# A change to a kernel

A Trainium2 kernel in Tile. Each change is traced through the code before it is run; then its result is given, and at the end why.

## The inputs

The reference program's inputs, by name, type and shape:

~~~text
L0_attn_hidden_states: float32 [16, 512, 256]
L0_attn_W_in: float32 [256, 1024]
L0_attn_conv_w: float32 [4, 512]
L0_attn_conv_b: float32 [512]
L0_attn_W_x: float32 [512, 48]
L0_attn_W_dt: float32 [16, 512]
L0_attn_b_dt: float32 [512]
L0_attn_A_log: float32 [512, 16]
L0_attn_D: float32 [512]
L0_attn_W_out: float32 [512, 256]
L0_ffn_w_gate: float32 [704, 256]
L0_ffn_w_up: float32 [704, 256]
L0_ffn_w_down: float32 [256, 704]
L1_attn_Wq: float32 [256, 256]
L1_attn_bq: float32 [256]
L1_attn_Wk: float32 [256, 256]
L1_attn_bk: float32 [256]
L1_attn_Wv: float32 [256, 256]
L1_attn_bv: float32 [256]
L1_attn_Wo: float32 [256, 256]
L1_attn_bo: float32 [256]
L1_ffn_base_w: float32 [256, 256]
L1_ffn_base_b: float32 [256]
L1_ffn_lora_A: float32 [256, 8]
L1_ffn_lora_B: float32 [8, 8, 256]
L1_ffn_router_w: float32 [8, 256]
L1_ffn_router_b: float32 [8]
~~~

## The kernel

This version passes the check below. Parts that the changes do not touch are left out, as marked.

~~~python
import itertools
from contextlib import ExitStack
import concourse.bass as bass
import concourse.tile as tile
from concourse import mybir
from concourse._compat import with_exitstack
from concourse.masks import make_identity
F32 = mybir.dt.float32
BF16 = mybir.dt.bfloat16
AF = mybir.ActivationFunctionType
ALU = mybir.AluOpType
AX = mybir.AxisListType
PSUM = bass.MemoryType.PSUM
P = 128
NB, SEQ, D = 16, 512, 256
NC4 = SEQ // P
KD = D // P
# ... lines 18 to 21 left out
NDC = DI // P
NS = 16
DTR = 16
DCONV = 4
NH, HD = 16, 16
NE, NR = 8, 8
NX = NE * NR + 1
# ... lines 29 to 62 left out
):
    nc = tc.nc
    const = ctx.enter_context(tc.tile_pool(name="const", bufs=1))
    ident = const.tile([P, P], F32, name="ident")
# ... lines 67 to 69 left out
    eps = const.tile([P, 1], F32, name="eps")
    nc.gpsimd.memset(eps, EPS)
    xs = []
# ... lines 73 to 82 left out
    def store_x(b):
        nc.sync.dma_start(out=out[b].rearrange("(c p) d -> p c d", p=P), in_=xs[b])
    def layernorm(b):
        x = xs[b]
        st = lnp.tile([P, NC4, 6], F32, name="st", tag="st")
        mv = lnp.tile([P, NC4, 2], F32, name="mv", tag="mv")
        for c in range(NC4):
            nc.vector.bn_stats(out=st[:, c, :], in_=x[:, c, :])
            nc.vector.bn_aggr(out=mv[:, c, :], in_=st[:, c, :])
        sd = lnp.tile([P, NC4], F32, name="sd", tag="sd")
        nc.scalar.activation(sd, mv[:, :, 1], AF.Sqrt, bias=eps)
        rs = lnp.tile([P, NC4], F32, name="rs", tag="rs")
        nc.vector.reciprocal(rs, sd)
        xh = lnp.tile([P, NC4, D], F32, name="xh", tag="xh")
        for c in range(NC4):
            nc.vector.tensor_scalar(
                xh[:, c, :], x[:, c, :], mv[:, c, 0:1], rs[:, c : c + 1],
                op0=ALU.subtract, op1=ALU.mult,
            )
        return xh
    def transpose_seq(xh, dst, psum_pool, tag, order=lambda ins: ins):
        for k in range(KD):
            pt = psum_pool.tile([P, SEQ], F32, name="pt", tag=tag)
            for c in range(NC4):
                order(nc.tensor.transpose(
# ... lines 108 to 113 stand in the diff
        s3 = src.rearrange("p (n k) -> p n k", k=BLK)
        d3 = dst.rearrange("p (n k) -> p n k", k=BLK)
        ns = pool.tile([P, nb], F32, name="ns", tag="q_ns")
        nc.vector.tensor_reduce(
            ns, s3, axis=AX.X, op=ALU.max, apply_absolute_value=True
        )
        nc.vector.tensor_scalar(ns, ns, -1.0 / 6.0, -1e-12, op0=ALU.mult, op1=ALU.min)
        ri = pool.tile([P, nb], F32, name="ri", tag="q_ri")
        nc.vector.reciprocal(ri, ns)
# ... lines 123 to 125 left out
        nc.vector.tensor_tensor(
            v3, s3, ri.unsqueeze(2).to_broadcast([P, nb, BLK]), op=ALU.mult
        )
        c = pool.tile([P, n], F32, name="c", tag="q_c")
        nc.scalar.activation(c, v, AF.Abs, scale=BIG)
        yield
        nc.vector.scalar_tensor_tensor(v, c, 1.5 * BIG, v, op0=ALU.max, op1=ALU.add)
        nc.vector.scalar_tensor_tensor(v, c, 1.5 * BIG, v, op0=ALU.max, op1=ALU.subtract)
        nc.vector.tensor_tensor(
            d3, v3, ns.unsqueeze(2).to_broadcast([P, nb, BLK]), op=ALU.mult
# ... lines 136 to 142 left out
    def ffn_phase(weights, src, dst, prepare=None, raws=(), keep=()):
        wgT, wuT, wdT = weights
        HF = DFF // 2
        with tc.tile_pool(name="f", bufs=2) as fp, tc.tile_pool(
            name="f_ps", bufs=2, space=PSUM
        ) as ps:
            xTs, hs, hqs = {}, {}, {}
# ... lines 150 to 173 left out
            def turn_up(q, dst):
                n = DFF // P
                for k in range(KD):
                    pt = ps.tile([P, 4, P], F32, name="pt", tag="tr")
# ... lines 178 to 184 left out
                pt = ps.tile([P, 4, P], F32, name="pt", tag="tr")
# ... lines 186 to 194 left out
            def turn_down(q, dst):
# ... lines 196 to 202 left out
                for f in range(KF):
                    pt = ps.tile([P, 4, P], F32, name="pt", tag="tr")
# ... lines 205 to 213 left out
            def make_x(b, xh=None):
                if xh is None:
                    xh = layernorm(b)
                xq = fp.tile([P, NC4, D], F32, name="xq", tag="xq")
                yield from quantise(
                    fp, xh.rearrange("p c d -> p (c d)"),
# ... lines 220 to 222 left out
                xT = fp.tile([P, KD, SEQ], F32, name="xT", tag="xT")
                transpose_seq(xq, xT, ps, "tr")
                xTs[b] = xT
            def make_h(b, pair, j):
                xT, h = xTs[b], hs[b, pair]
                c = pair * 2 + j
                for half in range(2):
                    h0 = j * DFF + half * HF
                    f0 = half * HF + (64 if j == 0 else 0)
                    g = ps.tile([P, HF], F32, name="g", tag="g")
                    u = ps.tile([P, HF], F32, name="u", tag="u")
                    for dst, w in ((g, wgT), (u, wuT)):
                        for k in range(KD):
                            nc.tensor.matmul(
                                dst, lhsT=xT[:, k, c * P : (c + 1) * P],
# ... lines 238 to 244 stand in the diff
                hq = fp.tile([P, 2 * DFF], F32, name="hq", tag="hq")
                hqs[b, pair] = hq
                yield from quantise(fp, h, hq, 2 * DFF)
            def make_o(b, pair, j):
                hq = hqs[b, pair]
                n = DFF // P
                f0 = j * (n + 1) * P
                hT = fp.tile([P, n, P], F32, name="hT", tag="hT")
                pt = ps.tile([P, 4, P], F32, name="pt", tag="tr")
                for f in range(4):
                    nc.tensor.transpose(
                        pt[:, f, :], hq[:, f0 + f * P : f0 + (f + 1) * P], ident
                    )
                nc.scalar.copy(hT[:, :4, :], pt)
                pt = ps.tile([P, 4, P], F32, name="pt", tag="tr")
                nc.tensor.transpose(pt[:, 0, :], hq[:, f0 + 4 * P : f0 + n * P], ident)
                if j == 0:
                    nc.tensor.transpose(pt[:, 1, :], hq[:, n * P : (n + 1) * P], ident)
                    rest = fp.tile([P, P], F32, name="rest", tag="rest")
                    nc.scalar.copy(rest, pt[:, 1, :])
                    open_o[b, pair] = [rest]
                nc.scalar.copy(hT[:, 4, :], pt[:, 0, :])
                o = ps.tile([P, D], F32, name="o", tag="o")
                for f in range(n):
                    last = nc.tensor.matmul(
# ... lines 270 to 281 left out
                for j, o in enumerate(os):
                    xc = xs[b][:, pair * 2 + j, :]
# ... lines 284 to 287 left out
            if raws:
# ... lines 289 to 296 left out
                first = make_x(0)
# ... lines 298 to 303 left out
            else:
                first = make_x(0, xs[0])
# ... lines 306 to 310 left out
            ahead = iter(())
            for n in range(len(units) + 2):
                H = units[n] if n < len(units) else None
                Q = units[n - 1] if 0 <= n - 1 < len(units) else None
                O = units[n - 2] if n >= 2 else None
                if H and H[1] == 0:
                    if H[0] + 3 < NB:
                        load_x(H[0] + 3, src and src[H[0] + 3])
                    ahead = make_x(H[0] + 1) if H[0] + 1 < NB else iter(())
# ... lines 320 to 343 left out
    def mamba_weights(mw):
# ... lines 345 to 393 left out
        with tc.tile_pool(name="mt", bufs=1) as mt:
            ct = mt.tile([P, NDC, DCONV], F32, name="ct")
# ... lines 396 to 404 left out
        for i in range(2):
            w["xp"].append(mw.tile([P, SEQ], F32, name=f"xp{i}"))
        w["xT"] = mw.tile([P, KD, SEQ], F32, name="xT")
        return w
    def mamba_phase(w, src, dst):
        with tc.tile_pool(name="m1", bufs=1) as m1, tc.tile_pool(
            name="m2", bufs=2
        ) as m2, tc.tile_pool(name="m_da", bufs=1, space=PSUM) as ps_da, tc.tile_pool(
            name="m_h", bufs=1, space=PSUM
        ) as ps_h, tc.tile_pool(name="m_y", bufs=1, space=PSUM) as ps_y, tc.tile_pool(
            name="m_ps", bufs=1, space=PSUM
        ) as ps, tc.tile_pool(name="m_d", bufs=2, space=bass.MemoryType.DRAM) as md:
# ... lines 417 to 443 left out
            spare = [y0, h0[:, 0, :], h0[:, 1, :]]
            turns = 0
            def mm():
# ... lines 447 to 450 left out
                return ps.tile([P, SEQ], F32, name="p", tag="mm")
# ... lines 452 to 470 left out
            def stats(b):
                st = m1.tile([P, NC4, 6], F32, name="st", tag="st", bufs=2)
                mv = m1.tile([P, NC4, 2], F32, name="mv", tag="mv", bufs=3)
# ... lines 474 to 482 left out
            def norm_scale(b):
                mv = norms[b]
                r, v, g, nm = (
# ... lines 486 to 503 left out
            def normalise(b, c0):
                r, nm = norms[b]
# ... lines 506 to 511 left out
            def prepare(b):
# ... lines 513 to 515 left out
                def turn(k):
                    p = mm()
                    for c in range(NC4):
                        tc.keep_in_program_order(nc.tensor.transpose(
                            p[:, c * P : (c + 1) * P], xh[:, c, k * P : (k + 1) * P], ident
                        ))
                    return p
# ... lines 523 to 539 left out
                def to_xp(c, p):
# ... lines 541 to 544 left out
                    xc = md.tile([4, 32, SEQ], F32, name="xc", tag="xc", bufs=4)
# ... lines 546 to 552 left out
                def to_u(c, p):
                    act(
                        us[c // 2][:, c % 2, :], p, AF.Identity,
                        bias=w["cb"][:, c : c + 1],
                    )
                xT = w["xT"]
                if b:
                    xh = xns.pop(b)
# ... lines 561 to 640 left out
                scale = norm_scale(b + 1)
# ... lines 642 to 702 left out
            def accumulate(b, c, k, g):
                if k == 0:
                    ys.append(ps_y.tile([P, SEQ], F32, name="y", tag="y"))
# ... lines 706 to 744 left out
            for t in range(STEPS * NB):
                b, c, k = where(t)
                s = t % STEPS
                if s == 0:
                    ahead = prepare(b + 1) if b + 1 < NB else close()
# ... lines 750 to 770 left out
                C = rows[b, k][:, :, 1, :]
# ... lines 772 to 785 left out
            finish_mult(*done.pop())
            for half in range(2):
                for _ in out_half(NB - 1, half):
                    pass
    def lora_weights(wpool):
        W = D + NE + NR
        wx = wpool.tile([P, KD, W], F32, name="lw_x")
        nc.sync.dma_start(
            out=wx[:, :, :D], in_=base_wT.rearrange("(k p) f -> p k f", p=P)
        )
        nc.sync.dma_start(
            out=wx[:, :, D : D + NE], in_=router_wT.rearrange("(k p) f -> p k f", p=P)
        )
        nc.sync.dma_start(
            out=wx[:, :, D + NE :], in_=lora_A.rearrange("(k p) f -> p k f", p=P)
        )
        nc.vector.tensor_scalar(wx[:, :, :D], wx[:, :, :D], 0.5, None, op0=ALU.mult)
        lb = wpool.tile([NX, D], F32, name="lw_B")
        nc.sync.dma_start(out=lb[: NE * NR, :], in_=lora_B.rearrange("e r d -> (e r) d"))
        nc.sync.dma_start(out=lb[NE * NR :, :], in_=base_b.unsqueeze(0))
        nc.vector.tensor_scalar(
            lb[NE * NR :, :], lb[NE * NR :, :], 0.5, None, op0=ALU.mult
        )
        br = wpool.tile([P, NE + NR], F32, name="lw_br")
# ... lines 810 to 940 stand in the diff
        HV = HD + 1
        VW = NH * HV + 16
        EOFF = (0, 512, 1024, 896)
        EW = 1280
        PEAK = (((3, 0),), ((2, 0),), ((1, 0), (0, 2 * P)))
        WEIGH = ((0,), (1,), (2, 3))
        wp, qs, ks, mxs, vas, qms, const, pools = {}, [], [], [], [], {}, {}, {}
        def constants(aw):
            for name, w in (("q", Wq), ("k", Wk), ("v", Wv), ("o", Wo)):
                t = aw.tile([P, KD, D], F32, name=f"w{name}")
                nc.sync.dma_start(out=t, in_=w.rearrange("(k p) f -> p k f", p=P))
                wp[name] = t
            bvb = aw.tile([P, D], F32, name="bvb")
            nc.sync.dma_start(out=bvb, in_=bv.unsqueeze(0).to_broadcast([P, D]))
            bob = aw.tile([P, D], F32, name="bob")
            nc.sync.dma_start(out=bob, in_=bo.unsqueeze(0).to_broadcast([P, D]))
            yield
            bq_t = aw.tile([P, KD], F32, name="bq_t")
            nc.sync.dma_start(out=bq_t, in_=bq.rearrange("(k p) -> p k", p=P))
            nc.vector.tensor_scalar(bq_t, bq_t, 0.25, None, op0=ALU.mult)
            bk_t = aw.tile([P, KD], F32, name="bk_t")
            nc.sync.dma_start(out=bk_t, in_=bk.rearrange("(k p) -> p k", p=P))
            prow = aw.tile([P, 1], F32, name="prow")
            nc.gpsimd.iota(
                prow, pattern=[[0, 1]], base=0, channel_multiplier=1,
# ... lines 966 to 989 left out
            for i in range(2):
                for j in range(NJ):
# ... lines 992 to 997 left out
                    nc.vector.tensor_scalar(
                        k, pos, slope[:, j : j + 1], neg_m, op0=ALU.mult, op1=ALU.add
                    )
                    ks.append(k)
                    yield
            id16 = aw.tile([P, P], BF16, name="id16")
            nc.vector.tensor_copy(id16, ident)
            mask = aw.tile([P, 2 * P], BF16, name="mask")
            nc.vector.memset(mask, 0.0)
            for i in range(2):
                square = mask[:, i * P : (i + 1) * P]
                nc.gpsimd.affine_select(
                    out=square, in_=square, compare_op=ALU.is_ge,
                    fill=MASKED, base=0, pattern=[[-1, P]], channel_multiplier=1,
                )
            mask_k = aw.tile([P, 2, P], BF16, name="mask_k")
            nc.vector.memset(mask_k, 0.0)
            for i in range(2):
                nc.gpsimd.affine_select(
                    out=mask_k[:, i, :], in_=mask_k[:, i, :], compare_op=ALU.is_ge,
                    fill=MASKED, base=0, pattern=[[1, P]], channel_multiplier=-1,
                )
            yield
            for r in range(3):
                if r < 2:
                    mx = aw.tile([P, NC4, 4, 32], F32, name=f"mx{r}")
# ... lines 1024 to 1031 stand in the diff
            )
        def at(b, j):
            return (b % 2) * NJ + j
        def matmul(out, **kw):
            tc.keep_in_program_order(nc.tensor.matmul(out, **kw))
        def transpose(out, in_):
            tc.keep_in_program_order(nc.tensor.transpose(out, in_, ident))
        def project(b):
            x = xs[b]
            ap, ps = pools["sbuf"], pools["psum"]
            st = ap.tile([P, NC4, 6], F32, name="st", tag="st")
            mv = ap.tile([P, NC4, 2], F32, name="mv", tag="mv")
            for c in range(NC4):
                nc.vector.bn_stats(out=st[:, c, :], in_=x[:, c, :])
                nc.vector.bn_aggr(out=mv[:, c, :], in_=st[:, c, :])
            v = ap.tile([P, NC4], F32, name="v", tag="v")
            g = ap.tile([P, NC4], F32, name="g", tag="g")
            rs = ap.tile([P, NC4], F32, name="rs", tag="rs")
            nc.vector.tensor_scalar(v, mv[:, :, 1], EPS, None, op0=ALU.add)
            with tc.issue_after(const["exp"].ins):
                nc.scalar.activation(rs, v, AF.Ln)
            nc.scalar.activation(rs, rs, AF.Exp, scale=-0.5)
            for _ in range(2):
                nc.vector.tensor_tensor(g, rs, v, op=ALU.mult)
                nc.vector.scalar_tensor_tensor(
                    g, g, -0.5, rs, op0=ALU.mult, op1=ALU.mult
                )
                nc.vector.scalar_tensor_tensor(
                    rs, g, 1.5, rs, op0=ALU.add, op1=ALU.mult
                )
            xh = ap.tile([P, NC4, D], F32, name="xh", tag="xh", bufs=1)
            for c in range(NC4):
                nc.vector.tensor_scalar(
                    xh[:, c, :], x[:, c, :], mv[:, c, 0:1], rs[:, c : c + 1],
                    op0=ALU.subtract, op1=ALU.mult,
                )
            yield 0, False
            xT = ap.tile([P, KD, SEQ], F32, name="xT", tag="xT", bufs=1)
            for k in range(KD):
                p = ps.tile([P, SEQ], F32, name="p", tag="mm")
                for c in range(NC4):
                    transpose(
                        p[:, c * P : (c + 1) * P], xh[:, c, k * P : (k + 1) * P]
# ... lines 1075 to 1095 stand in the diff
                            rhs=xT[:, k, :], start=(k == 0), stop=(k == KD - 1),
# ... lines 1097 to 1105 stand in the diff
                        )
                    else:
                        nc.vector.tensor_scalar(
                            r, p, bk_t[:, m : m + 1], None, op0=ALU.add
                        )
                    for h in range(8):
                        i, j = h % 4, 2 * m + h // 4
                        nc.sync.dma_start(
                            out=ring[at(b, j)][32 * i : 32 * i + HD, :],
                            in_=r[HD * h : HD * (h + 1), :],
# ... lines 1116 to 1122 stand in the diff
                        matmul(
                            p[:, c, :], lhsT=xT[:, k, t * P : (t + 1) * P],
                            rhs=wp["v"][:, k, :], start=(k == 0), stop=(k == KD - 1),
# ... lines 1126 to 1134 stand in the diff
                    p.rearrange("p c (h e) -> p c h e", e=HD),
                    bvb.rearrange("p (h e) -> p h e", e=HD).unsqueeze(1).to_broadcast(
                        [P, 2, NH, HD]
                    ),
                    op=ALU.add,
                )
                xc = x[:, 2 * half : 2 * half + 2, :]
                with tc.issue_after(values.ins):
                    nc.vector.tensor_tensor(
                        xc, xc, bob.unsqueeze(1).to_broadcast([P, 2, D]), op=ALU.add
                    )
                yield 3, False
        def peak_score(b, j, part, pair, s):
            q, k = qs[at(b, j)], ks[at(b, j)]
# ... lines 1149 to 1160 left out
        def peak_max(b, j, part, pair, s):
            mx = mxs[(b * NJ + j) % 2]
# ... lines 1163 to 1173 left out
        def peak_rows(b, j):
            mx = mxs[(b * NJ + j) % 2]
            ap, ps = pools["sbuf"], pools["psum"]
# ... lines 1177 to 1214 left out
        def apply(b, j, eT, o):
            va = vas[b % 3]
# ... lines 1217 to 1225 left out
        def divide(j, o, os):
            ap, ps = pools["sbuf"], pools["psum"]
# ... lines 1228 to 1244 left out
        def close(b, os):
            ap, ps = pools["sbuf"], pools["psum"]
            oT = ap.tile([P, KD, SEQ], F32, name="oTk", tag="oTk", bufs=1)
            for k in range(KD):
                p = ps.tile([P, SEQ], F32, name="p", tag="mm")
# ... lines 1250 to 1253 left out
                nc.scalar.copy(oT[:, k, :], p)
                yield 2, False
            for half in range(2):
                r = ps.tile([P, 2, D], F32, name="r", tag="mm")
                for c in range(2):
                    t = 2 * half + c
                    for k in range(KD):
                        matmul(
                            r[:, c, :], lhsT=oT[:, k, t * P : (t + 1) * P],
                            rhs=wp["o"][:, k, :], start=(k == 0), stop=(k == KD - 1),
                        )
                    if c == 0:
                        yield 3, True
                xc = xs[b][:, 2 * half : 2 * half + 2, :]
# ... lines 1268 to 1286 stand in the diff
                half = [False, False]
                def aside(cost, last):
                    nonlocal owed
                    owed += cost
                    source, empty = 0, 0
                    while owed > 0 or (last and any(half)):
                        if any(half):
                            source = half.index(True)
                        if source == 0:
                            got = next(side[0], None) if side else None
                            if got is None and side:
                                side.pop(0)
                                continue
                        else:
                            got = next(ahead, None)
                        if got is None:
                            empty += 1
                            if empty == 2:
                                owed = 0
                                break
                        else:
                            empty = 0
                            owed -= got[0]
                            half[source] = got[1]
# ... lines 1311 to 1322 stand in the diff
                    for n in (NC4 * NX, NC4 * (NE + NR), NC4 * NE, NC4):
                        got.append(four[3][:, o : o + n])
                        o += n
                    return got
                def mix_norm(b):
                    x = xs[b]
                    st = ap.tile([P, NC4, 6], F32, name="st", tag="st")
                    mv = ap.tile([P, NC4, 2], F32, name="mv", tag="mv")
                    for c in range(NC4):
                        nc.vector.bn_stats(out=st[:, c, :], in_=x[:, c, :])
                        nc.vector.bn_aggr(out=mv[:, c, :], in_=st[:, c, :])
                    v = ap.tile([P, NC4], F32, name="v", tag="v")
                    g = ap.tile([P, NC4], F32, name="g", tag="g")
                    rs = ap.tile([P, NC4], F32, name="rs", tag="rs")
                    nc.vector.tensor_scalar(v, mv[:, :, 1], EPS, None, op0=ALU.add)
                    with tc.issue_after(const["exp"].ins):
                        nc.scalar.activation(rs, v, AF.Ln)
                    nc.scalar.activation(rs, rs, AF.Exp, scale=-0.5)
                    for _ in range(2):
                        nc.gpsimd.tensor_tensor(g, rs, v, op=ALU.mult)
                        nc.gpsimd.tensor_tensor(g, g, rs, op=ALU.mult)
                        nc.gpsimd.tensor_scalar(
# ... lines 1345 to 1351 stand in the diff
                        xh = ap.tile([P, NC4, D], F32, name="xh", tag="xh", bufs=1)
                    else:
                        xh = ap.tile([P, KD, SEQ], F32, name="xT", tag="xT", bufs=1)
                        xh = xh.rearrange("p k s -> p (k s)").rearrange(
# ... lines 1356 to 1362 stand in the diff
                            )
                            continue
                        nc.scalar.activation(
                            xh[:, c, :], x[:, c, :], AF.Identity,
                            bias=g[:, c : c + 1], scale=rs[:, c : c + 1],
                        )
                    xhs[b] = xh
                def mix_turn(b):
                    xT = parts(b)[:KD]
                    for k in range(KD):
                        p = ps.tile([P, SEQ], F32, name="p", tag="mm")
                        for c in range(NC4):
                            transpose(
                                p[:, c * P : (c + 1) * P],
                                xhs[b][:, c, k * P : (k + 1) * P],
                            )
                        nc.scalar.copy(xT[k], p)
                        yield 2, False
                def mix_base(b):
                    W = D + NE + NR
                    *xT, _, cb, s, ex, mx = parts(b)
                    cb = cb.rearrange("p (c n) -> p c n", c=NC4)
                    s = s.rearrange("p (c n) -> p c n", c=NC4)
                    ex = ex.rearrange("p (c n) -> p c n", c=NC4)
# ... lines 1387 to 1393 stand in the diff
                        else:
                            o = ps_s.tile([P, 2, SEQ], F32, name="s", tag="sp", bufs=2)
                        for j in range(m):
                            c = c0 + j
                            for k in range(KD):
                                matmul(
                                    o[:, j, :W], lhsT=xT[k][:, c * P : (c + 1) * P],
                                    rhs=wx[:, k, :], start=(k == 0), stop=(k == KD - 1),
# ... lines 1402 to 1404 left out
                        nc.vector.tensor_tensor(
                            s[:, c0 : c0 + m, :], o[:, :, D:W],
                            br.unsqueeze(1).to_broadcast([P, m, NE + NR]), op=ALU.add,
                        )
                        xc = xs[b][:, c0 : c0 + m, :]
                        nc.vector.tensor_tensor(xc, xc, o[:, :, :D], op=ALU.add)
                        if c0 < NC4 - m:
                            yield 3, False
                    lg, mid = s[:, :, :NE], s[:, :, NE:]
                    nc.vector.tensor_reduce(mx, lg, axis=AX.X, op=ALU.max)
                    nc.vector.tensor_tensor(
                        ex, lg, mx.unsqueeze(2).to_broadcast([P, NC4, NE]),
                        op=ALU.subtract,
# ... lines 1418 to 1421 left out
                    gt = ap.tile([P, NC4, NE], BF16, name="gt", tag="gt", bufs=1)
                    nc.vector.tensor_tensor(
                        gt, ex, mx.unsqueeze(2).to_broadcast([P, NC4, NE]), op=ALU.mult
                    )
                    nc.vector.tensor_tensor(
                        cb[:, :, : NE * NR].rearrange("p c (e r) -> p c e r", e=NE),
                        gt.unsqueeze(3).to_broadcast([P, NC4, NE, NR]),
                        mid.unsqueeze(2).to_broadcast([P, NC4, NE, NR]), op=ALU.mult,
                    )
                    yield 3, False
                def mix_experts(b):
                    *_, cT, cb, s, ex, mx = parts(b)
                    cb = cb.rearrange("p (c n) -> p c n", c=NC4)
                    p = ps.tile([P, SEQ], F32, name="p", tag="mm")
                    for c in range(NC4):
                        transpose(p[:NX, c * P : (c + 1) * P], cb[:, c, :])
                    nc.scalar.copy(cT[:NX, :], p[:NX, :])
                    yield 2, False
                    for half_ in range(2):
                        o = ps.tile([P, 2, D], F32, name="r", tag="mm")
                        for j in range(2):
                            c = 2 * half_ + j
                            matmul(
                                o[:, j, :], lhsT=cT[:NX, c * P : (c + 1) * P], rhs=lb,
                                start=True, stop=True,
# ... lines 1447 to 1453 stand in the diff
                    for b in range(2):
                        yield from mix_turn(b)
                        mix_norm(b + 2)
                    for b in range(2):
# ... lines 1458 to 1477 stand in the diff
                    C = units[u - 1] if 0 <= u - 1 < len(units) else None
                    Dn = units[u - 2] if u >= 2 else None
# ... lines 1480 to 1486 stand in the diff
                        mix_norm(0)
                        mix_norm(1)
                    for n, (part, pair) in enumerate(steps):
                        W = C if n else Dn
                        wpart, wpair = steps[n - 1]
                        turns = []
                        if A:
                            sp = ps_s.tile([P, 2, SEQ], F32, name="s", tag="sp", bufs=2)
                            turns.append(peak_score(*A, part, pair, sp))
                        if W:
                            sw = ps_s.tile([P, 2, SEQ], F32, name="s", tag="sw")
                            turns.append(weigh_score(*W, wpart, wpair, sw))
                        while turns:
                            turns = [t for t in turns if next(t, turns) is not turns]
                        if W:
                            weigh_exp(*W, wpart, wpair, sw, eTs[W])
                        if A:
                            peak_max(*A, part, pair, sp)
                        if n == 0:
                            if C:
                                peak_rows(*C)
                                eTs[C] = ap.tile([P, 4, EW], F32, name="eT", tag="eT")
                            if Dn:
                                if Dn[1] == 0:
                                    oss[Dn[0]] = ap.tile([P, NC4, D], F32, name="os", tag="os")
                                o = ps.tile([P, SEQ], F32, name="o", tag="mm")
                                apply(*Dn, eTs.pop(Dn), o)
                                side.append(divide(Dn[1], o, oss[Dn[0]]))
                                next(side[-1])
# ... lines 1516 to 1523 stand in the diff
                        elif n:
                            owed += over / 4
                        if n:
                            aside((4 if n == 1 else 3) if A else 5, n == 5)
                while side:
                    aside(4, True)
                for _ in ahead:
                    pass
    fd = ctx.enter_context(
        tc.tile_pool(name="fd", bufs=1, space=bass.MemoryType.DRAM)
    )
    xd, xe = (
        [fd.tile([P, NC4, D], F32, name=f"{n}{b}") for b in range(NB)] for n in ("xd", "xe")
    )
    with tc.tile_pool(name="mw", bufs=1) as mw:
        with tc.tile_pool(name="x", bufs=1) as xp, tc.tile_pool(
            name="fw", bufs=1
        ) as fw, tc.tile_pool(name="ln", bufs=2) as lnp:
            hold_x(xp)
            weights = ffn_weights(fw)
            kept = [
                fd.tile([P, t.shape[1], t.shape[2]], F32, name=f"wd{i}")
                for i, t in enumerate(weights)
# ... lines 1547 to 1553 left out
    xp = ctx.enter_context(tc.tile_pool(name="x2", bufs=1))
# ... lines 1555 to 1557 left out
    with tc.tile_pool(name="fw2", bufs=1) as fw, tc.tile_pool(
        name="ln2", bufs=2
    ) as lnp:
        weights = []
# ... lines 1562 to 1566 left out
    lw = ctx.enter_context(tc.tile_pool(name="lw", bufs=1))
    weights = lora_weights(lw)
# ... lines 1569 to 1600 left out
def kernel(**inputs):
# ... lines 1602 to 1608 left out
    for name in _INS:
# ... lines 1610 to 1612 left out
        args.append(
            nc.dram_tensor(
# ... lines 1615 to 1617 left out
    for i, (shape, dtype) in enumerate(_OUTS):
        dt = _mybir.dt.from_np(_np.dtype(dtype))
        args.append(nc.dram_tensor(f"out_{i}_dram", shape, dt, kind="ExternalOutput").ap())
# ... lines 1621 to 1625 left out
~~~

## The check

Each version is built for the chip and then run in the instruction-level simulator with its race detector on. The run must end, and the outputs must be finite and agree with the reference within bounds. A version can fail by a data race, a semaphore race, a deadlock, NaN or inf, wrong values, a read of memory that it has not written, or a refusal by the build. The simulator fills memory that was never written with NaN and refuses most reads of bytes that still belong to an earlier tile. Tile gives a tile its slot at its first write; tiles of one tag take their slots in the order in which the code first writes them, while other ready work may be reordered; a deadlock over slots is found when the kernel is built. The race detector takes semaphore waits and drains, with what follows from them, as order. Queue order serves between TensorE's matmuls and transposes, except in the row-tile case below; on another engine it does not order a compute instruction's write after an earlier compute instruction's read, whatever the distance. It also counts as data races, when nothing orders them, two engines on one PSUM bank and 32-partition quadrant, reads included; two matmuls from different row tiles of one tiling mode into one bank and quadrant; and two Pool instructions in which different Q7 cores both read or both write the same 16 partitions, the cores being counted from each operand's start partition. A wait on an engine's compute instruction covers its earlier compute instructions. Most reads of SBUF or PSUM bytes last written under another tensor's name are refused, padding included.

## Change 1, to the kernel above

~~~diff
--- before.py
+++ after.py
@@ -108,6 +108,7 @@
                     pt[:, c * P : (c + 1) * P], xh[:, c, k * P : (k + 1) * P], ident
                 ))
             nc.scalar.copy(dst[:, k, :], pt)
+    silu = []
     BIG = float(2 ** 22)
     def quantise(pool, src, dst, n):
         nb = n // BLK
@@ -238,7 +239,7 @@
                                 rhs=w[:, k, f0 : f0 + HF], start=(k == 0), stop=(k == KD - 1),
                             )
                     sl = fp.tile([P, HF], F32, name="sl", tag="sl", bufs=3)
-                    nc.scalar.activation(sl, g, AF.Silu)
+                    silu.append(nc.scalar.activation(sl, g, AF.Silu))
                     nc.vector.tensor_tensor(h[:, h0 : h0 + HF], sl, u, op=ALU.mult)
             def quantise_h(b, pair):
                 h = hs.pop((b, pair))
@@ -810,131 +811,6 @@
         nc.vector.memset(br, 0.0)
         nc.sync.dma_start(out=br[:, :NE], in_=router_b.unsqueeze(0).to_broadcast([P, NE]))
         return wx, lb, br
-    def lora_phase(weights, last, beside=None, heads=None):
-        wx, lb, br = weights
-        W = D + NE + NR
-        with tc.tile_pool(name="l", bufs=2) as lp, tc.tile_pool(
-            name="l_b", bufs=2, space=PSUM
-        ) as ps_b, tc.tile_pool(name="l_ps", bufs=2, space=PSUM) as ps:
-            xhs, xTs, copies = {}, {}, []
-            cbs = []
-            for i in range(3):
-                cb = lp.tile([P, NC4, NX], F32, name=f"cb{i}", tag=f"cb{i}", bufs=1)
-                nc.gpsimd.memset(cb[:, :, NE * NR :], 1.0)
-                cbs.append(cb)
-            def norm(b):
-                x = xs[b]
-                st = lp.tile([P, NC4, 6], F32, name="st", tag="st")
-                mv = lp.tile([P, NC4, 2], F32, name="mv", tag="mv")
-                for c in range(NC4):
-                    nc.vector.bn_stats(out=st[:, c, :], in_=x[:, c, :])
-                    nc.vector.bn_aggr(out=mv[:, c, :], in_=st[:, c, :])
-                sd = lp.tile([P, NC4], F32, name="sd", tag="sd")
-                nc.scalar.activation(sd, mv[:, :, 1], AF.Sqrt, bias=eps)
-                rs = lp.tile([P, NC4], F32, name="rs", tag="rs")
-                nc.vector.reciprocal(rs, sd)
-                nm = lp.tile([P, NC4], F32, name="nm", tag="nm")
-                nc.vector.scalar_tensor_tensor(
-                    nm, mv[:, :, 0], -1.0, rs, op0=ALU.mult, op1=ALU.mult
-                )
-                xh = lp.tile([P, NC4, D], F32, name="xh", tag="xh")
-                for c in range(NC4):
-                    nc.scalar.activation(
-                        xh[:, c, :], x[:, c, :], AF.Identity,
-                        bias=nm[:, c : c + 1], scale=rs[:, c : c + 1],
-                    )
-                xhs[b] = xh
-            def turn(b):
-                xT = lp.tile([P, KD, SEQ], F32, name="xT", tag="xT")
-                transpose_seq(xhs.pop(b), xT, ps, "tr")
-                xTs[b] = xT
-            def base(b):
-                xT = xTs.pop(b)
-                s = lp.tile([P, NC4, NE + NR], F32, name="s", tag="s")
-                for half in range(2):
-                    o = ps_b.tile([P, 2, SEQ], F32, name="ob", tag="ob")
-                    for j in range(2):
-                        c = 2 * half + j
-                        for k in range(KD):
-                            nc.tensor.matmul(
-                                o[:, j, :W], lhsT=xT[:, k, c * P : (c + 1) * P],
-                                rhs=wx[:, k, :], start=(k == 0), stop=(k == KD - 1),
-                            )
-                    nc.vector.tensor_tensor(
-                        s[:, 2 * half : 2 * half + 2, :], o[:, :, D:W],
-                        br.unsqueeze(1).to_broadcast([P, 2, NE + NR]), op=ALU.add,
-                    )
-                    xc = xs[b][:, 2 * half : 2 * half + 2, :]
-                    nc.vector.tensor_tensor(xc, xc, o[:, :, :D], op=ALU.add)
-                lg, mid = s[:, :, :NE], s[:, :, NE:]
-                mx = lp.tile([P, NC4], F32, name="mx", tag="mx")
-                nc.vector.tensor_reduce(mx, lg, axis=AX.X, op=ALU.max)
-                ex = lp.tile([P, NC4, NE], F32, name="ex", tag="ex")
-                nc.vector.tensor_tensor(
-                    ex, lg, mx.unsqueeze(2).to_broadcast([P, NC4, NE]), op=ALU.subtract
-                )
-                nc.scalar.activation(ex, ex, AF.Exp)
-                nc.vector.tensor_reduce(mx, ex, axis=AX.X, op=ALU.add)
-                nc.vector.reciprocal(mx, mx)
-                gt = lp.tile([P, NC4, NE], BF16, name="gt", tag="gt")
-                nc.vector.tensor_tensor(
-                    gt, ex, mx.unsqueeze(2).to_broadcast([P, NC4, NE]), op=ALU.mult
-                )
-                cb = cbs[b % 3]
-                nc.vector.tensor_tensor(
-                    cb[:, :, : NE * NR].rearrange("p c (e r) -> p c e r", e=NE),
-                    gt.unsqueeze(3).to_broadcast([P, NC4, NE, NR]),
-                    mid.unsqueeze(2).to_broadcast([P, NC4, NE, NR]), op=ALU.mult,
-                )
-            def experts(b):
-                cb = cbs[b % 3]
-                pt = ps.tile([P, SEQ], F32, name="ct", tag="tr")
-                for c in range(NC4):
-                    nc.tensor.transpose(
-                        pt[:NX, c * P : (c + 1) * P], cb[:, c, :], ident
-                    )
-                cT = lp.tile([NX, SEQ], F32, name="cT", tag="cT")
-                copies.append(nc.scalar.copy(cT, pt[:NX, :]))
-                for half in range(2):
-                    o = ps.tile([P, 2, D], F32, name="o", tag="o")
-                    for j in range(2):
-                        c = 2 * half + j
-                        nc.tensor.matmul(
-                            o[:, j, :], lhsT=cT[:, c * P : (c + 1) * P], rhs=lb,
-                            start=True, stop=True,
-                        )
-                    xc = xs[b][:, 2 * half : 2 * half + 2, :]
-                    nc.vector.tensor_tensor(xc, xc, o, op=ALU.add)
-                if last:
-                    store_x(b)
-            for b in range(NB + 3):
-                if 0 <= b - 3:
-                    experts(b - 3)
-                if 0 <= b - 2 < NB:
-                    base(b - 2)
-                if 0 <= b - 1 < NB:
-                    turn(b - 1)
-                if b < NB:
-                    norm(b)
-                if heads is not None:
-                    if 0 < b < NB:
-                        next(beside, None)
-                        if b % 2:
-                            next(beside, None)
-                    if b == NB - 1:
-                        for _ in beside:
-                            pass
-                    if b == NB:
-                        norm(0)
-                    if b == NB + 1:
-                        turn(0)
-                        first = heads(0, xTs.pop(0), None, ps, "tr", nc.tensor.matmul)
-                        for _ in range(4):
-                            next(first)
-                    if b == NB + 2:
-                        for _ in first:
-                            pass
-        return copies[-1]
     def attn_phase(weights):
         RS, RM = HD, HD + 1
         NJ = NH // 4
@@ -1024,8 +900,7 @@
                     nc.gpsimd.memset(mx, 0.0)
                     mxs.append(mx)
                 va = aw.tile([P, NC4, VW], F32, name=f"va{r}")
-                if r == 0:
-                    nc.gpsimd.memset(va, 1.0)
+                nc.gpsimd.memset(va, 1.0)
                 vas.append(va)
             const.update(
                 bvb=bvb, bob=bob, bq_t=bq_t, bk_t=bk_t, id16=id16, mask=mask, mask_k=mask_k
@@ -1075,21 +950,10 @@
                     )
                 nc.scalar.copy(xT[:, k, :], p)
                 yield 2, False
-            yield from heads(b, xT, ap, ps, "mm", matmul)
-        def heads(b, xT, ap, ps, tag, matmul):
-            x = xs[b]
-            spare = iter(())
-            if ap is None:
-                spare = iter(
-                    [
-                        va.rearrange("p c w -> p (c w)")[:, i * SEQ : (i + 1) * SEQ]
-                        for va in vas[1:] for i in range(2)
-                    ]
-                )
             bvb, bob, bq_t, bk_t = (const[n] for n in ("bvb", "bob", "bq_t", "bk_t"))
             for m in range(KD):
                 for name, ring in (("q", qs), ("k", ks)):
-                    p = ps.tile([P, SEQ], F32, name="p", tag=tag)
+                    p = ps.tile([P, SEQ], F32, name="p", tag="mm")
                     for k in range(KD):
                         matmul(
                             p, lhsT=wp[name][:, k, m * P : (m + 1) * P],
@@ -1097,9 +961,7 @@
                         )
                         if k == 0:
                             yield 3, True
-                    r = next(spare, None)
-                    if r is None:
-                        r = ap.tile([P, SEQ], F32, name=f"{name}u", tag=f"{name}u")
+                    r = ap.tile([P, SEQ], F32, name=f"{name}u", tag=f"{name}u")
                     if name == "q":
                         nc.scalar.activation(
                             r, p, AF.Identity, bias=bq_t[:, m : m + 1], scale=0.25
@@ -1116,7 +978,7 @@
                         )
                     yield 3, False
             for half in range(2):
-                p = ps.tile([P, 2, D], F32, name="p", tag=tag)
+                p = ps.tile([P, 2, D], F32, name="p", tag="mm")
                 for c in range(2):
                     t = 2 * half + c
                     for k in range(KD):
@@ -1126,9 +988,6 @@
                         )
                     if c == 0:
                         yield 3, True
-                if ap is None and half == 0:
-                    for va in vas[1:]:
-                        nc.gpsimd.memset(va, 1.0)
                 dst = vas[b % 3][:, 2 * half : 2 * half + 2, : NH * HV]
                 values = nc.vector.tensor_tensor(
                     dst.rearrange("p c (h e) -> p c h e", e=HV)[:, :, :, :HD],
@@ -1268,19 +1127,17 @@
                 nc.vector.tensor_tensor(xc, xc, r, op=ALU.add)
                 yield 3, False
         with tc.tile_pool(name="aw", bufs=1) as aw:
-            behind = lora_phase(weights, False, constants(aw), heads)
             with tc.tile_pool(name="a", bufs=2) as ap, tc.tile_pool(
                 name="a_s", bufs=1, space=PSUM
             ) as ps_s, tc.tile_pool(name="a_ps", bufs=2, space=PSUM) as ps:
                 pools.update(sbuf=ap, psum=ps)
-                with tc.issue_after(behind.ins):
+                with tc.issue_after(silu[-1].ins):
                     const["exp"] = nc.scalar.preload_act_table_set("natural_log_exp_and_others")
                 units = [(b, j) for b in range(NB) for j in range(NJ)]
-                coming = {}
+                coming, none_left = {}, iter(())
                 def begin(b):
                     coming[b] = project(b)
                     next(coming[b])
-                begin(1)
                 ahead = iter(())
                 eTs, oss, side = {}, {}, []
                 owed = 0
@@ -1311,12 +1168,12 @@
                         source = 1 - source
                 wx, lb, br = weights
                 rows_of, xhs, started = [], {}, set()
-                free = [t for j in range(NJ) for t in (qs[at(NB - 2, j)], ks[at(NB - 2, j)])]
+                free = []
                 def parts(b):
-                    if b % 4 < 2:
+                    if free and b % 4 < 2:
                         four = free[4 * (b % 2) : 4 * (b % 2) + 4]
                     else:
-                        e = rows_of[0].rearrange("p i w -> p (i w)")
+                        e = rows_of[b % 4 // 2].rearrange("p i w -> p (i w)")
                         o = 2048 * (b % 2)
                         four = [e[:, o + SEQ * i : o + SEQ * (i + 1)] for i in range(4)]
                     o, got = 0, four[:3]
@@ -1345,7 +1202,7 @@
                             g, g, -0.5, 1.5, op0=ALU.mult, op1=ALU.add
                         )
                         nc.gpsimd.tensor_tensor(rs, rs, g, op=ALU.mult)
-                    if b >= 4:
+                    if b >= 4 or not free:
                         nc.gpsimd.tensor_tensor(g, mv[:, :, 0], rs, op=ALU.mult)
                         nc.gpsimd.tensor_scalar(g, g, -1.0, None, op0=ALU.mult)
                     if b % 2 == 0:
@@ -1356,7 +1213,7 @@
                             "p (c d) -> p c d", c=NC4
                         )
                     for c in range(NC4):
-                        if b < 4:
+                        if b < 4 and free:
                             nc.vector.tensor_scalar(
                                 xh[:, c, :], x[:, c, :], mv[:, c, 0:1],
                                 rs[:, c : c + 1], op0=ALU.subtract, op1=ALU.mult,
@@ -1387,7 +1244,7 @@
                     if b % 4 not in started:
                         started.add(b % 4)
                         nc.gpsimd.memset(cb[:, :, NE * NR :], 1.0)
-                    m = 1 if b < 2 else 2
+                    m = 1 if b < 2 and free else 2
                     for c0 in range(0, NC4, m):
                         if m == 1:
                             o = ps.tile([P, 1, SEQ], F32, name="p", tag="mm")
@@ -1447,7 +1304,7 @@
                             )
                         xc = xs[b][:, 2 * half_ : 2 * half_ + 2, :]
                         nc.vector.tensor_tensor(xc, xc, o, op=ALU.add)
-                        if half_ == 1:
+                        if half_ == 1 and free:
                             store_x(b)
                         yield 3, False
                 def mix_first():
@@ -1458,20 +1315,36 @@
                         yield from mix_base(b)
                     for b in range(2):
                         yield from mix_experts(b)
-                def mix_rest():
-                    for n in range(3, NB + 4):
+                def mix_rounds(first):
+                    for n in range(first + 1, NB + 4):
                         none = iter(())
                         turn = mix_turn(n - 1) if n - 1 < NB else none
-                        base = mix_base(n - 2) if 2 <= n - 2 < NB else none
-                        expert = mix_experts(n - 4) if 2 <= n - 4 else none
-                        if 4 <= n < NB:
+                        base = mix_base(n - 2) if first <= n - 2 < NB else none
+                        expert = mix_experts(n - 4) if first <= n - 4 else none
+                        if first + 2 <= n < NB:
                             mix_norm(n)
+                        if not free:
+                            if n < NB:
+                                next(making, None)
+                            if n == NB + 1:
+                                begin(0)
                         for of in (
                             turn, base, base, expert, turn, base, expert, base, expert
                         ):
                             got = next(of, None)
                             if got is not None:
                                 yield got
+                making = constants(aw)
+                for _ in range(2):
+                    rows_of.append(ap.tile([P, 4, EW], F32, name="eT", tag="eT"))
+                mix_norm(0)
+                mix_norm(1)
+                for _ in mix_rounds(0):
+                    next(coming.get(0, none_left), None)
+                for _ in coming.pop(0):
+                    pass
+                started.clear()
+                begin(1)
                 steps = [(part, pair) for part in range(3) for pair in range(2)]
                 for u in range(len(units) + 2):
                     A = units[u] if u < len(units) else None
@@ -1480,7 +1353,11 @@
                     if A and A[1] == 0:
                         for _ in ahead:
                             pass
-                        ahead = coming.pop(A[0] + 1, None) or mix_first()
+                        ahead = coming.pop(A[0] + 1, None)
+                        if ahead is None:
+                            for j in range(NJ):
+                                free.extend((qs[at(NB - 2, j)], ks[at(NB - 2, j)]))
+                            ahead = mix_first()
                     if A and A[1] == 2 and A[0] + 2 < NB:
                         begin(A[0] + 2)
                     if A == (NB - 1, 0):
@@ -1516,8 +1393,8 @@
                                 if Dn[1] == NJ - 1:
                                     side.append(close(Dn[0], oss.pop(Dn[0])))
                         if u == len(units) and n == 0:
-                            rows_of.append(ap.tile([P, 4, EW], F32, name="eT", tag="eT"))
-                            ahead = itertools.chain(ahead, mix_rest())
+                            rows_of[1] = ap.tile([P, 4, EW], F32, name="eT", tag="eT")
+                            ahead = itertools.chain(ahead, mix_rounds(2))
                         if n == 1:
                             over = min(owed, 0)
                             owed -= over
~~~

### Trace

1. The hunks in order:
   - A list `silu` is added, and each Silu activation on `sl` is appended to it.
   - `lora_phase` goes, with its pools `l`, `l_b`, `l_ps`.
   - All three `va` tiles are set to 1.0 in `constants`.
   - `heads` is folded into `project`, with PSUM tag "mm" and tiles `qu`/`ku`. The `spare` scratch in `vas[1:]` goes, and so does its later memset.
   - The table preload is placed after `silu[-1]`.
   - `free` starts empty. `parts` uses `rows_of[b % 4 // 2]` when `free` is empty or b % 4 >= 2.
   - `mix_norm`, `mix_base` and `mix_experts` test `free`.
   - `mix_rest` becomes `mix_rounds(first)`, which is run once with 0 before the attention and once with 2 at the end.
   - `rows_of` gets two "eT" tiles at first, and index 1 is replaced at the end.

2. Names first. Does anything still use `behind`, `heads`, `spare` or `tag`? The printed lines use none of them. `const["exp"]` is set by the preload before the first `mix_norm(0)` reads it. `making`, `wx`, `free`, `started`, `ps_s` and `pools` are all bound before `mix_rounds(0)` is iterated. `none_left` is an empty iterator, so `next(coming.get(0, none_left), None)` is harmless until `coming[0]` exists.

3. Does the preload come late enough? `sl` tiles share one tag and are first written in code order, so `silu[-1]` is the last Silu on ScalarE. The last `make_x` with its Sqrt feeds that chain. Later FFN ScalarE work is copies and Abs. The Trainium skill's activation page says the cheap functions stand in every table set, and that a compiler pass loads tables where they are needed. The new Ln and Exp in `mix_norm` go after the preload by `tc.issue_after(const["exp"].ins)`.

4. Bounds of `parts` with `free` empty: an "eT" tile is 4*1280 = 5120 floats per partition. o is 0 or 2048 and four pieces of 512 end at 4096. The fourth piece holds 260 + 64 + 32 + 4 = 360 floats, under 512. For b = 0, 1 the tile is `rows_of[0]`; for 2, 3 it is `rows_of[1]`.

5. `mix_rounds(0)` by hand:
   - n=1: turn(0).
   - n=2: norm(2), turn(1), base(0).
   - n=3: norm(3), turn(2), base(1).
   - n=4: norm(4), turn(3), base(2), expert(0).
   - n=5: turn(4) rewrites the xT pieces of b=0, last read by base(0) at n=2.
   - n=6: base(4) rewrites the cb last read by expert(0) at n=4.
   - n=17: base(15), expert(13). n=19: expert(15).

   Every sequence gets each stage. Turn is called twice and yields twice; expert is called three times and yields three times. Base is called four times, and part of its yielding is left out (1402 to 1404). The old `mix_rest` used the same nine-entry tuple for the same m = 2 form.

6. Is a column of `cb` read without being written? `started` is empty, so each b % 4 gets `nc.gpsimd.memset(cb[:, :, NE * NR :], 1.0)`, and the product writes the other 64 columns. `started.clear()` makes the second pass repeat the memset on the new storage.

7. Is `g` right for b < 4 in the first pass? `if b >= 4 or not free` forms -mean*rs, and the loop's `if b < 4 and free` is false, so the Identity path reads that g. In the second pass `free` is filled at A = (15, 0), before `mix_norm(0)` in that same unit, so the VectorE path uses mv and rs directly. The two tests agree.

8. Tags "xh" and "xT", bufs=1: norm(2) takes "xh" after turn(0) at n=1, and norm(3) takes "xT" after turn(1) at n=2. At n=17 `begin(0)` takes "xh", last read by turn(14) at n=15. project(0)'s xT follows turn(15) at n=16. No later reader of an older tile stands behind the new first write.

9. The first-pass loop interleaves project(0) without the `half` rule of `aside`. Can the two "mm" slots lock up? project holds a tile across `yield 3, True`. Between that and its next step at most one mix step runs. An expert step first writes one "mm" tile and evacuates it, and base uses "sp". So tile A holds one slot, B takes the other and is released by its copy or add, and A then closes. At most two are live, and no third is written before A ends. Tiles A and B also have their own banks, so `start` in one does not clear the other's bits.

10. "eT", bufs=2: `rows_of[0]` is first written at n=1, `rows_of[1]` at n=3. The first attention `eT` comes third and needs `rows_of[0]` released after expert(13) at n=17, already issued. The fourth needs expert(15), issued at n=19. Later `rows_of[0]` is never read, since b % 4 < 2 goes to `free`. At u = 64, n = 0, the replacement for `rows_of[1]` comes after `apply` has consumed the second last unit's eT, and mix_first touches only `parts(0)` and `parts(1)`.

11. Is `constants` finished before project(0) reads `const["bvb"]`? The old drain `for _ in beside` is gone. `next(making, None)` runs for n = 1 to 15, 15 calls, so at most 14 yields are allowed. The printed ones are 1 after bob, 8 in the i, j loop and 1 after mask_k: 10. Lines 966 to 989 and 992 to 997 are left out. With 10 the eleventh call finishes, and four calls are spare. Within the printed lines this holds; more than four hidden yields would make a KeyError.

12. Removed order: the spare use of `vas[1:]` disappears together with its later memset, and the new memset at creation precedes every value write. q and k scratch now comes from `qu`/`ku`, tags that `project` already used. PSUM is 2*2 for "sp", 2 for "sw" and 2 for "mm": 8 banks, as before, with the lora pools gone.

13. Values and stores: `if half_ == 1 and free: store_x(b)` keeps the first pass from storing, as the old `last=False` did. `begin(0)` reads xs[0], finished by expert(0) at n=4. begin(1) follows the whole pass. `coming.pop(1)` at A = (0, 0) finds project(1). At A = (15, 0) the pop gives None, and `free` gets eight tiles in the old order.

14. Weighing: no fault appears in the printed lines. The riskiest new access is project(0)'s read of the constants without a drain, closed by `if n < NB: next(making, None)` with 15 calls against 10 printed yields. Next is the unguarded interleaving on "mm", closed by at most one mix step per project step. The forecast is a pass, with the left-out yields as the main doubt.

Verdict before the run: it passes the check (chance of passing: 82 in 100).

### Result

The version passed the check.

## Why change 1 passed

A near version deadlocked:

~~~text
DeadlockException: Deadlock detected!
Tile xT_17833 (needed by I-17839, InstTensorCopy from kernel.py::951) is waiting for a slot of tag 'xT' (without tag= or offset=, a tile's tag is its name) of pool 'a' (bufs=1); all of that tag's slots are held by xT_17747.
Tile mv_19356 (needed by I-19358, InstBNStatsAggregate from kernel.py::921) is waiting for a slot of tag 'mv' (without tag= or offset=, a tile's tag is its name) of pool 'a' (bufs=2); all of that tag's slots are held by mv_18230, mv_18780.
[cut]
~~~

From that version to this one:

~~~diff
--- before.py
+++ after.py
@@ -1327,5 +1327,5 @@
                             if n < NB:
                                 next(making, None)
-                            if n == NB:
+                            if n == NB + 1:
                                 begin(0)
                         for of in (
~~~

It could most easily have broken on tag "xT", which has bufs=1. For odd b, `mix_norm` puts its normalised rows in a tile of that tag, and `project` takes the same tag for its transposes. `mix_norm(15)` fills the tile at n=15, and `mix_turn(15)` reads it in two steps at n=16.

`if n == NB + 1:` starts `begin(0)` at n=17, when `turn` is empty, so the last reader is already issued.

In the near version `begin(0)` ran at n=16. The tuple is `turn, base, base, expert, turn, ...`, and each yield advanced project(0). Its `nc.scalar.copy(xT[:, k, :], p)` therefore came before the second turn step. The message names that copy at line 951 waiting for "xT", held by xT_17747, likely the `mix_norm(15)` tile. `transpose` uses `tc.keep_in_program_order`, and project(0) also fills the two "mm" slots with results that cannot be evacuated, so the second turn step is likely stuck behind it. The wait on mv, at project's `bn_aggr`, is likely a consequence.

The deciding rule, from the message and the code: a tile's slot must be free before its next first write, so the older tile's last reader must not be ordered behind that write.

On a chip. No chip run of this version is shown, and a pass in the simulator leaves that open.

The trace in hindsight. Step 8 decided it: "project(0)'s xT follows turn(15) at n=16", which is exactly the line in which the near version differed.

Step 2 is false in "The printed lines use none of them": `spare = [y0, h0[:, 0, :], h0[:, 1, :]]` and `transpose_seq`'s `tag` are still printed, though as locals of other functions, so nothing dangles.

Step 11 recounts correctly: 15 calls against 2*4+2 = 10 printed yields, with the left-out lines unknown. The pass settles that `constants` ends in time. It also settles step 9's doubt over two "mm" slots, and step 5's over the unseen `mix_base` yields, as far as the check goes. Step 14 ranked the constants first, although the "xT" handover was the tighter place.

To carry over. When a generator that takes a bufs=1 tag is interleaved with another that shares the tag, check that the older tile's last read is issued before the newcomer's first write, counting the round in which each starts.
